# A change to a kernel

A Trainium2 kernel in raw Bass. Each change is traced through the code before it is run; then its result is given, and at the end why.

## The inputs

From the reference program:

~~~python
kernel_name = 'mk_conv_preact_d4_conv_nhwc128_r2_e324a9'
~~~

The reference program's inputs, by name, type and shape:

~~~text
x: float32 [1, 256, 256, 64]
L0_conv_mask: float32 [1, 256, 256]
L0_conv_norm_w: float32 [64]
L0_conv_norm_b: float32 [64]
L0_conv_w_left: float32 [64, 64]
L0_conv_w_right: float32 [64, 64]
L0_conv_w_lgate: float32 [64, 64]
L0_conv_w_rgate: float32 [64, 64]
L0_conv_w_ogate: float32 [64, 64]
L0_conv_onorm_w: float32 [64]
L0_conv_onorm_b: float32 [64]
L0_conv_w_out: float32 [64, 64]
L1_conv_norm_a: float32 [64]
L1_conv_norm_b: float32 [64]
L1_conv_Wl: float32 [64, 64]
L1_conv_bl: float32 [64]
L1_conv_Wr: float32 [64, 64]
L1_conv_br: float32 [64]
L1_conv_Wlg: float32 [64, 64]
L1_conv_blg: float32 [64]
L1_conv_Wrg: float32 [64, 64]
L1_conv_brg: float32 [64]
L1_conv_Wog: float32 [64, 64]
L1_conv_bog: float32 [64]
L1_conv_on_a: float32 [64]
L1_conv_on_b: float32 [64]
L1_conv_Wo: float32 [64, 64]
L1_conv_bo: float32 [64]
L2_conv_mask: float32 [1, 256, 256]
L2_conv_w_a_p: float32 [64, 64]
L2_conv_b_a_p: float32 [64]
L2_conv_w_a_g: float32 [64, 64]
L2_conv_b_a_g: float32 [64]
L2_conv_w_b_p: float32 [64, 64]
L2_conv_b_b_p: float32 [64]
L2_conv_w_b_g: float32 [64, 64]
L2_conv_b_b_g: float32 [64]
L2_conv_w_g: float32 [64, 64]
L2_conv_b_g: float32 [64]
L2_conv_w_z: float32 [64, 64]
L2_conv_b_z: float32 [64]
L2_conv_ln_in_scale: float32 [64]
L2_conv_ln_in_bias: float32 [64]
L2_conv_ln_out_scale: float32 [64]
L2_conv_ln_out_bias: float32 [64]
L3_conv_ln_in_g: float32 [64]
L3_conv_ln_in_b: float32 [64]
L3_conv_ln_out_g: float32 [64]
L3_conv_ln_out_b: float32 [64]
L3_conv_Wl: float32 [64, 64]
L3_conv_bl: float32 [64]
L3_conv_Wr: float32 [64, 64]
L3_conv_br: float32 [64]
L3_conv_Wo: float32 [64, 64]
L3_conv_bo: float32 [64]
L3_conv_Wlg: float32 [64, 64]
L3_conv_blg: float32 [64]
L3_conv_Wrg: float32 [64, 64]
L3_conv_brg: float32 [64]
L3_conv_Wog: float32 [64, 64]
L3_conv_bog: float32 [64]
~~~

## The kernel

This version passes the check below. Parts that the changes do not touch are left out, as marked.

~~~python
from contextlib import ExitStack
import concourse.bass as bass
from concourse import mybir
F32 = mybir.dt.float32
BF16 = mybir.dt.bfloat16
F16 = mybir.dt.float16
ALU = mybir.AluOpType
ACT = mybir.ActivationFunctionType
P = 128
N = 256
C = 64
HALF = 32
NT = N // P
BLK = 16
COLS = 2048
NCH = N * N // 2 // COLS
BANK = 512
EPS = 1e-5
GW = 2 * BANK
X_SCALE = 1024.0
W_SCALE = 1024.0
CREDIT = 64
LAYERS = [
    dict(k_is_b=True, masked=True, low=True, left_a=True, gate_first=True, div=1.0),
    dict(k_is_b=False, masked=False, low=False, left_a=False, gate_first=True, div=float(N)),
    dict(k_is_b=True, masked=True, low=False, left_a=True, gate_first=False, div=1.0),
    dict(k_is_b=False, masked=False, low=False, left_a=True, gate_first=False, div=1.0),
]
K_CENTER, K_MEAN, K_GROUP, K_IDENT, K_DROP, K_FIRST, K_KEEP, K_ONE, K_END = 0, 128, 256, 384, 512, 640, 768, 769, 770
W_CAT, W_BIAS, W_OUT, W_VEC, W_END = 0, 320, 640, 768, 773
V_NW, V_NB, V_OW, V_OB, V_BO = range(5)
class Sem:
    def __init__(self, handle):
        self.s, self.n = handle, CREDIT
    def past(self, n):
        return self.base + n
def pipeline(eng, rounds, per, *stages):
    for k in range(per):
        for run, lag in stages:
            if k >= lag:
                run(0, k - lag)
    with eng.Fori(1, rounds) as i:
        for k in range(per):
            for run, lag in stages:
                run(i if k >= lag else i - 1, (k - lag) % per)
    for k in range(max(lag for _, lag in stages)):
        for run, lag in stages:
            if k < lag:
                run(rounds - 1, per + k - lag)
def build(nc, x_in, masks, consts, params, out):
    ctx = ExitStack()
    with ctx:
        def sb(name, shape, dt=F32):
            return ctx.enter_context(nc.sbuf_tensor(name, shape, dt))
        sems = []
        def sem(name):
            s = Sem(ctx.enter_context(nc.semaphore(name)))
            sems.append(s)
            return s
        XT = nc.dram_tensor("XT", [NCH, P, COLS], F32).ap()
        XH = nc.dram_tensor("XH", [NCH, 2, P, COLS], F16).ap()
        XHA = nc.dram_tensor("XHA", [2, P, NT, N // 2, P], F16).ap()
        OS = nc.dram_tensor("OS", [NT, N // 16, 4, P, 256], F32).ap()
        OSL = nc.dram_tensor("OSL", [NT, N // 16, 4, P, 256], BF16).ap()
        LR = sb("LR", [P, NT, C, N])
# ... lines 66 to 68 left out
        class Arena:
            def __init__(self):
                self.at = 0
            def take(self, cols):
                v = flat[:, self.at:self.at + cols]
                self.at += cols
                assert self.at <= NT * C * N
                return v
        obuf = [sb(f"obuf{i}", [P, 16 * 256]) for i in range(2)]
# ... lines 78 to 101 left out
        banks = [ctx.enter_context(nc.psum_tensor(f"bank{i}", [P, GW], F32)) for i in range(4)]
        def bank(i):
            return banks[i // 2][:, (i % 2) * BANK:(i % 2 + 1) * BANK]
# ... lines 105 to 108 left out
        stored = [sem(f"stored{i}") for i in range(4)]
        prep = sem("prep")
        step = sem("step")
        enter_paired = sem("enter_paired")
# ... lines 113 to 122 left out
        centered_out = sem("centered_out")
        highs_ready = sem("highs_ready")
        lows_ready = sem("lows_ready")
# ... lines 126 to 150 left out
        def advance(*counts):
            for sem_, n in counts:
                sem_.n += n
        K = lambda c, rows=P: kst[0:rows, c:c + P]
        def vector_of(number):
            return lambda i, rows=P: prms[number % 2][0:rows, W_VEC + i:W_VEC + i + 1]
# ... lines 157 to 162 left out
            def _(sp):
                for s in sems:
                    sp.sem_inc(s.s, CREDIT)
                sp.dma_start(kst[:, :], consts).then_inc(prep.s, 16)
                load_parameters(sp, 0)
                sp.wait_ge(prep.s, prep.n + 48)
            @block.vector
            def _(dve):
                dve.memset(eps1[:, :], EPS)
                dve.memset(ones1[:, :], 1.0)
                dve.memset(epsx[:, :], EPS / X_SCALE ** 2)
        advance((prep, 48))
        def pair_chunk(dram, ut, vb):
            return dram[bass.ds(8 * ut, 8), :, bass.ds(vb * 256, 256)].rearrange("g p f -> p g f")
        def xh_chunk(n, part, rows, k_is_b):
            if k_is_b:
                return XH[bass.ds(n, 1), part, rows, :].rearrange("o p f -> p (o f)")
            return XHA[part, rows, :, bass.ds(8 * n, 8), :].rearrange("p t j a -> p t (j a)")
        def xh_cols(buf, k_is_b):
            return buf if k_is_b else buf.rearrange("p (t f) -> p t f", t=NT)
        def pair_cols(buf, q):
            return buf.rearrange("p (g f) -> p g f", g=8)[:, :, 64 * q:64 * q + 64]
        def by_b(buf, q):
            return buf.rearrange("p (j g r) -> p g j r", g=8, r=16)[:, :, 4 * q:4 * q + 4, :]
        def by_token_cols(buf, q):
            return pair_cols(buf, q).rearrange("p g (j r) -> p g j r", r=16)
        xt_chunks = [flat[:, h * COLS:(h + 1) * COLS] for h in range(2)]
        def load_xt_chunk(sp, n, h, k_is_b):
            if k_is_b:
                sp.dma_start(xt_chunks[h], XT[bass.ds(n, 1), :, :].rearrange("o p f -> p (o f)")) \
                    .then_inc(loaded[h].s, 16)
            else:
                sp.dma_start(xt_chunks[h].rearrange("p (g f) -> p g f", g=16),
                             XT[:, :, bass.ds(n * 128, 128)].rearrange("g p f -> p g f")) \
                    .then_inc(loaded[h].s, 16)
        def load_xh_chunk(sp, n, h, k_is_b):
            for s in range(2):
                for part in range(2):
                    sp.dma_start(xh_cols(xh_b[h][s][C * part:C * part + C, :], k_is_b),
                                 xh_chunk(n, part, slice(C * s, C * s + C), k_is_b)) \
                        .then_inc(landed[h].s, 16)
        def fold(number):
            prm, vec, wog, unscale = prms[number % 2], vector_of(number), wogs[number % 2], unscales[number % 2]
            wout_c, bias_c, late = wout_cs[number % 2], bias_cs[number % 2], not LAYERS[number]["gate_first"]
            w_cat, w_out = prm[0:C, W_CAT:W_CAT + 320], prm[:, W_OUT:W_OUT + P]
            most, scale = small[:, 8:9], small[:, 10:11]
# ... lines 209 to 224 left out
            def on_act(act):
                act.wait_ge(weights.s, weights.n + 2)
                act.activation(magnitudes, wproj, ACT.Abs).then_inc(weights.s, 1)
# ... lines 228 to 234 left out
            def copy(dve):
                dve.wait_ge(weights.s, weights.n + 1)
                dve.tensor_copy(wproj, bank(3)[:, 0:320]).then_inc(weights.s, 1)
            def greatest(dve):
                dve.wait_ge(weights.s, weights.n + 3)
                dve.reduce_max(most, magnitudes, mybir.AxisListType.X).then_inc(weights.s, 1)
# ... lines 241 to 258 left out
                dve.wait_ge(weights.s, weights.n + 13)
                dve.tensor_tensor(wlow[:, :], wproj, whigh[:, :], ALU.subtract).then_inc(weights.s, 1)
                dve.wait_ge(weights.s, weights.n + 14)
                for s in range(2):
                    for part, w in enumerate((whigh, wlow)):
                        dve.tensor_copy(wog[part][C * s:C * s + C, C * s:C * s + C],
                                        w[C * s:C * s + C, 256:320]).then_inc(weights.s, 1)
            return on_pe, on_act, start, copy, greatest, rest
        def advance_fold(number):
            advance((weights, 18), (folded, 4))
            if not LAYERS[number]["gate_first"]:
                advance((folded, 1), (late_folded, 3))
        ar = Arena()
        e_n = [ar.take(COLS) for _ in range(2)]
        e_x = [ar.take(COLS) for _ in range(2)]
        e_t = [ar.take(COLS) for _ in range(2)]
        x_nat = x_in.rearrange("o (t a) (s v) c -> t (o a) s (v c)", t=NT, s=2)
        def load_x(sp, h, n=None):
            ut, vb = (0, h) if n is None else n
            sp.dma_start(e_n[h].rearrange("p (s f) -> p s f", s=2),
                         x_nat[ut, :, :, bass.ds(vb * 1024, 1024)]).then_inc(loaded[h].s, 16)
        fold_pe, fold_act, fold_start, fold_copy, fold_greatest, fold_rest = fold(0)
        with nc.Block() as block:
            @block.sync
            def _(sp):
                for h in range(2):
                    load_x(sp, h)
            @block.tensor
            def _(pe):
                fold_pe(pe)
            @block.scalar
            def _(act):
                fold_act(act)
            @block.vector
            def _(dve):
                fold_start(dve)
                fold_copy(dve)
                fold_greatest(dve)
                fold_rest(dve)
        advance_fold(0)
        with nc.Block() as block:
            @block.sync
            def _(sp):
                with sp.Fori(1, NCH // 2) as i:
                    for h in range(2):
                        n = 2 * i + h
                        sp.wait_ge(enter_paired.s, enter_paired.n + n - 1)
                        sp.sem_inc(tick.s, 1)
                        load_x(sp, h, (i // 4, (2 * i + h) % 8))
            @block.tensor
            def _(pe):
                with pe.Fori(0, NCH // 2) as i:
                    for h in range(2):
                        pe.wait_ge(enter_paired.s, enter_paired.n + 2 * i + h + 1)
                        for q in range(4):
                            b = 4 * h + q
                            pe.wait_ge(enter_copied.s, enter_copied.n + 8 * i + b - 7)
                            for j in range(4):
                                last = pe.transpose(
                                    bank(b).rearrange("p (g j r) -> p g j r", g=8, j=4)[:, :, j, :],
                                    e_x[h][:, (4 * q + j) * P:(4 * q + j + 1) * P], K(K_IDENT))
                            last.then_inc(enter_turned.s, 1)
            @block.scalar
            def _(act):
                with act.Fori(0, NCH // 2) as i:
                    for h in range(2):
                        act.wait_ge(stored[h].s, stored[h].n + 16 * i)
                        act.wait_ge(enter_counted.s, enter_counted.n + 8 * i + 4 * h - 4)
                        for q in range(4):
                            act.wait_ge(enter_turned.s, enter_turned.n + 8 * i + 4 * h + q + 1)
                            act.activation(pair_cols(e_t[h], q),
                                           bank(4 * h + q).rearrange("p (g f) -> p g f", g=8),
                                           ACT.Copy).then_inc(enter_copied.s, 1)
                        act.wait_ge(enter_copied.s, enter_copied.n + 8 * i + 4 * h + 4)
                        ut, vb = i // 4, (2 * i + h) % 8
                        act.dma_start(pair_chunk(XT, ut, vb), e_t[h].rearrange("p (g f) -> p g f", g=8)) \
                            .then_inc(stored[h].s, 16)
            @block.vector
            def _(dve):
                def pair(i, k):
                    if k % 4 == 0:
                        h = k // 4
                        dve.wait_ge(loaded[h].s, loaded[h].n + 16 * i + 16)
                        dve.wait_ge(enter_turned.s, enter_turned.n + 8 * i + k - 4)
                        dve.tensor_copy(e_x[h].rearrange("p (v s c) -> p s v c", s=2, c=C),
                                        e_n[h].rearrange("p (s v c) -> p s v c", s=2, c=C)) \
                            .then_inc(enter_paired.s, 1)
                def count(i, k):
                    dve.wait_ge(enter_copied.s, enter_copied.n + 8 * i + k + 1)
                    dve.bn_stats(stats[:, bass.ds(8 * i + k, 1), :].rearrange("p o f -> p (o f)"),
                                 pair_cols(e_t[k // 4], k % 4)).then_inc(enter_counted.s, 1)
                pipeline(dve, NCH // 2, 8, (pair, 0), (count, 4))
        advance((loaded[0], 8 * NCH), (loaded[1], 8 * NCH), (stored[0], 8 * NCH), (stored[1], 8 * NCH),
                (enter_paired, NCH), (enter_turned, 4 * NCH), (enter_copied, 4 * NCH), (enter_counted, 4 * NCH))
        def prepare(number, layer):
            mean, var = small[:, 0:1], small[:, 1:2]
            dev, second, logarithm, a, b, cb = (small[:, i:i + 1] for i in range(2, 8))
            with nc.Block() as block:
                @block.sync
                def _(sp):
                    for h in range(4):
                        sp.wait_ge(stored[h].s, stored[h].n)
                    for h in range(2):
                        load_xt_chunk(sp, h, h, layer["k_is_b"])
                @block.tensor
                def _(pe):
                    pe.wait_ge(step.s, step.n + 1)
                    pe.matmul(bank(0)[:, 0:1], K(K_GROUP), mean, start=True, stop=True).then_inc(step.s, 1)
                    pe.wait_ge(step.s, step.n + 4)
                    pe.matmul(bank(1)[:, 0:1], K(K_GROUP), second, start=True, stop=True).then_inc(step.s, 1)
                    pe.wait_ge(step.s, step.n + 8)
                    pe.matmul(bank(2)[:, 0:1], K(K_CENTER), b, start=True, stop=True).then_inc(step.s, 1)
                @block.scalar
                def _(act):
                    act.preload_act_table_set("natural_log_exp_and_others")
                    act.wait_ge(step.s, step.n + 5)
                    act.activation(logarithm, bank(1)[:, 0:1], ACT.Ln, bias=eps1[:, :]).then_inc(step.s, 1)
                    act.wait_ge(step.s, step.n + 6)
                    act.activation(a, logarithm, ACT.Exp, scale=-0.5).then_inc(step.s, 1)
                @block.vector
                def _(dve):
                    dve.bn_aggr(small[:, 0:2], stats[:, :, :].rearrange("p t f -> p (t f)")).then_inc(step.s, 1)
                    dve.wait_ge(step.s, step.n + 2)
                    dve.tensor_tensor(dev, mean, bank(0)[:, 0:1], ALU.subtract).then_inc(step.s, 1)
                    dve.wait_ge(step.s, step.n + 3)
                    dve.scalar_tensor_tensor(second, dev, dev, var, ALU.mult, ALU.add).then_inc(step.s, 1)
                    dve.wait_ge(step.s, step.n + 7)
                    dve.tensor_scalar(b, bank(0)[:, 0:1], a, -1.0, ALU.mult, ALU.mult).then_inc(step.s, 1)
                    dve.tensor_scalar(cen[:, :], K(K_CENTER), a, None, ALU.mult).then_inc(step.s, 1)
                    dve.wait_ge(step.s, step.n + 10)
                    dve.tensor_copy(cb, bank(2)[:, 0:1]).then_inc(step.s, 1)
            advance((step, 11))
        def norm(number, layer):
            ar = Arena()
            assert ar.at == 0 and ar.take(2 * COLS) is not None
            xa = xt_chunks
            high, low = ([ar.take(COLS // 2).bitcast(F16), v[:, :, :].rearrange("p t n -> p (t n)").bitcast(F16)]
                         for v in (sum1, sum2))
            sq, yc, lnv, rs = ([ar.take(GW) for _ in range(k)] for k in (2, 4, 2, 4))
            cb, k_is_b = small[:, 7:8], layer["k_is_b"]
            keep, one = kst[:, K_KEEP:K_KEEP + 1], kst[:, K_ONE:K_ONE + 1]
            with nc.Block() as block:
                @block.sync
                def _(sp):
                    def store(n, h):
                        sp.wait_ge(lows_ready.s, lows_ready.n + 2 * n + 2)
                        sp.sem_inc(tick.s, 1)
                        for part, v in enumerate((high[h], low[h])):
                            sp.dma_start(xh_chunk(n, part, slice(0, P), k_is_b), xh_cols(v, k_is_b)) \
                                .then_inc(stored[h].s, 16)
                    def load_next(i, k):
                        sp.wait_ge(centered.s, centered.n + 4 * i + 2 * k + 2)
                        sp.sem_inc(tick.s, 1)
                        load_xt_chunk(sp, 2 * i + k + 2, k, k_is_b)
                    pipeline(sp, NCH // 2 - 1, 2, (load_next, 0), (lambda i, k: store(2 * i + k, k), 1))
                    for h in range(2):
                        sp.wait_ge(stored[h].s, stored[h].n + 64)
                    for h in range(2):
                        load_xh_chunk(sp, h, h, k_is_b)
                    for h in range(2):
                        store(NCH - 2 + h, h)
                    for h in range(2, 4):
                        load_xh_chunk(sp, h, h, k_is_b)
                    sp.wait_ge(stored[0].s, stored[0].n + 16 * NCH)
                @block.tensor
                def _(pe):
                    def center(i, k):
                        h, t = divmod(k, 2)
                        if t == 0:
                            pe.wait_ge(loaded[h].s, loaded[h].n + 16 * i + 16)
                        pe.wait_ge(centered_out.s, centered_out.n + 4 * i + k - 1)
                        for u in range(2):
                            at = 2 * t + u
                            cols = xa[h][:, at * BANK:(at + 1) * BANK] if k_is_b else \
                                xa[h].rearrange("p (g j r) -> p j g r", g=16, j=8)[
                                    :, 4 * (at % 2):4 * (at % 2) + 4, 8 * (at // 2):8 * (at // 2) + 8, :]
                            last = pe.matmul(banks[k % 2][:, u * BANK:(u + 1) * BANK], cen[:, :], cols,
                                             start=True, stop=True)
                        last.then_inc(centered.s, 1)
                    def vary(i, k):
                        pe.wait_ge(squared.s, squared.n + 4 * i + k + 1)
                        pe.wait_ge(logged.s, logged.n + 4 * i + k - 1)
                        for u in range(2):
                            last = pe.matmul(banks[2 + k % 2][:, u * BANK:(u + 1) * BANK], K(K_MEAN),
                                             sq[k % 2][:, u * BANK:(u + 1) * BANK], start=True, stop=True)
                        last.then_inc(variance.s, 1)
                    pipeline(pe, NCH // 2, 4, (center, 0), (vary, 1))
                @block.scalar
                def _(act):
                    def square(i, k):
                        act.wait_ge(centered.s, centered.n + 4 * i + k + 1)
                        act.wait_ge(variance.s, variance.n + 4 * i + k - 1)
                        act.activation(sq[k % 2], banks[k % 2][:, :], ACT.Square, bias=cb).then_inc(squared.s, 1)
                    def root(i, k):
                        act.wait_ge(variance.s, variance.n + 4 * i + k + 1)
                        act.wait_ge(rooted.s, rooted.n + 4 * i + k - 1)
                        act.activation(lnv[k % 2], banks[2 + k % 2][:, :], ACT.Ln, bias=epsx[:, :],
                                       scale=1.0 / X_SCALE ** 2).then_inc(logged.s, 1)
                        act.wait_ge(logged.s, logged.n + 4 * i + k + 1)
                        act.wait_ge(normed.s, normed.n + 4 * i + k - 3)
                        act.activation(rs[k], lnv[k % 2], ACT.Exp, scale=-0.5).then_inc(rooted.s, 1)
                    act.preload_act_table_set("natural_log_exp_and_others")
                    pipeline(act, NCH // 2, 4, (square, 0), (root, 1))
                @block.gpsimd
                def _(pool):
                    def multiply(i, k):
                        pool.wait_ge(rooted.s, rooted.n + 4 * i + k + 1)
                        pool.wait_ge(centered_out.s, centered_out.n + 4 * i + k + 1)
                        pool.tensor_tensor(yc[k], yc[k], rs[k], ALU.mult).then_inc(normed.s, 1)
                    pipeline(pool, NCH // 2, 4, (multiply, 0))
                @block.vector
                def _(dve):
                    def copy_out(i, k):
                        dve.wait_ge(squared.s, squared.n + 4 * i + k + 1)
                        dve.wait_ge(lows_ready.s, lows_ready.n + 4 * i + k - 3)
                        dve.tensor_scalar(yc[k], banks[k % 2][:, :], cb, keep, ALU.add, ALU.mult) \
                            .then_inc(centered_out.s, 1)
                    def split(i, k):
                        h, cols = k // 2, slice((k % 2) * GW, (k % 2 + 1) * GW)
                        dve.wait_ge(normed.s, normed.n + 4 * i + k + 1)
                        if k % 2 == 0:
                            dve.wait_ge(stored[h].s, stored[h].n + 32 * i)
                        dve.tensor_scalar(high[h][:, cols], yc[k], one, None, ALU.add).then_inc(highs_ready.s, 1)
                        dve.wait_ge(highs_ready.s, highs_ready.n + 4 * i + k + 1)
                        dve.scalar_tensor_tensor(low[h][:, cols], yc[k], one, high[h][:, cols],
                                                 ALU.add, ALU.subtract).then_inc(lows_ready.s, 1)
                    pipeline(dve, NCH // 2, 4, (copy_out, 0), (split, 2))
            advance((loaded[0], 8 * NCH), (loaded[1], 8 * NCH), (stored[0], 16 * NCH), (stored[1], 16 * NCH),
                    (centered, 2 * NCH), (variance, 2 * NCH), (squared, 2 * NCH), (logged, 2 * NCH),
                    (rooted, 2 * NCH), (normed, 2 * NCH), (centered_out, 2 * NCH), (highs_ready, 2 * NCH),
                    (lows_ready, 2 * NCH))
        def project(number, layer, half):
            k_is_b, masked = layer["k_is_b"], layer["masked"]
            dest = LRb if layer["low"] else LR
            gate, unscale = msg if masked else sig, unscales[number % 2]
            by_vector, by_pool = (1, 5), (0, 2, 3, 4, 6, 7)
            def where(n, g):
                if k_is_b:
                    return g // 4, 16 * n + 4 * (g % 4)
                return g // 2 % 2, P * (g // 4) + 8 * n + 4 * (g % 2)
            with nc.Block() as block:
                @block.sync
                def _(sp):
                    for h in range(2):
                        sp.wait_ge(stored[h].s, stored[h].n)
                    if half == 1:
                        for h in range(2, 4):
                            load_xh_chunk(sp, h, h, k_is_b)
                    with sp.Fori(1, NCH // 4) as i:
                        for h in range(4):
                            n = 4 * i + h
                            sp.wait_ge(projected.s, projected.n + 8 * n - 24)
                            sp.sem_inc(tick.s, 1)
                            load_xh_chunk(sp, n, h, k_is_b)
                @block.tensor
                def _(pe):
                    with pe.Fori(0, NCH // 4) as i:
                        for h in range(4):
                            pe.wait_ge(landed[h].s, landed[h].n + 64 * i + 64)
                            for g in range(8):
                                pe.wait_ge(products_ready.s, products_ready.n + 32 * i + 8 * h + g - 7)
                                for j in range(4):
                                    x = xh_b[h][g // 4]
                                    if k_is_b:
                                        tokens = x.rearrange("p (b r) -> p b r", r=16)[:, :, 4 * (g % 4) + j]
                                    else:
                                        tokens = x[:, (4 * (g % 4) + j) * P:(4 * (g % 4) + j + 1) * P]
                                    for part, w in enumerate((whigh, wlow)):
                                        last = pe.matmul(bank(g)[:, j * P:(j + 1) * P], tokens,
                                                         w[:, half * P:(half + 1) * P], start=part == 0, stop=part == 1)
                                last.then_inc(projected.s, 1)
                @block.scalar
                def _(act):
                    act.preload_act_table_set("sigmoid_and_others")
                    with act.Fori(0, NCH // 4) as i:
                        for h in range(4):
                            for g in range(8):
                                group = 32 * i + 8 * h + g
                                act.wait_ge(projected.s, projected.n + group + 1)
                                if not masked:
                                    act.wait_ge(products_ready.s, products_ready.n + group - 7)
                                elif g in by_vector:
                                    act.wait_ge(gate_masked_v.s, gate_masked_v.n + 2 * (4 * i + h) + by_vector.index(g) - 1)
                                else:
                                    act.wait_ge(gates_masked.s, gates_masked.n + 6 * (4 * i + h) + by_pool.index(g) - 5)
                                act.activation(sig[g], bank(g).rearrange("p (m c) -> p c m", m=4)[:, C:, :],
                                               ACT.Sigmoid, scale=unscale).then_inc(gates_ready.s, 1)
                if masked:
                    @block.gpsimd
                    def _(pool):
                        with pool.Fori(0, NCH // 4) as i:
                            for h in range(4):
                                for g in by_pool:
                                    group = 32 * i + 8 * h + g
                                    kt, m = where(4 * i + h, g)
                                    pool.wait_ge(gates_ready.s, gates_ready.n + group + 1)
                                    pool.wait_ge(products_ready.s, products_ready.n + group - 7)
                                    pool.tensor_tensor(msg[g], sig[g],
                                                       mask_sb[:, kt, bass.ds(m, 4)].unsqueeze(1).broadcast_to([P, C, 4]),
                                                       ALU.mult).then_inc(gates_masked.s, 1)
                @block.vector
                def _(dve):
                    with dve.Fori(0, NCH // 4) as i:
                        for h in range(4):
                            for g in range(8):
                                group = 32 * i + 8 * h + g
                                kt, m = where(4 * i + h, g)
                                if masked and g + 1 in by_vector:
                                    kt_v, m_v = where(4 * i + h, g + 1)
                                    dve.wait_ge(gates_ready.s, gates_ready.n + group + 2)
                                    dve.wait_ge(products_ready.s, products_ready.n + group - 6)
                                    dve.tensor_tensor(msg[g + 1], sig[g + 1],
                                                      mask_sb[:, kt_v, bass.ds(m_v, 4)].unsqueeze(1).broadcast_to([P, C, 4]),
                                                      ALU.mult).then_inc(gate_masked_v.s, 1)
                                if not masked:
                                    dve.wait_ge(gates_ready.s, gates_ready.n + group + 1)
                                elif g in by_vector:
                                    dve.wait_ge(gate_masked_v.s, gate_masked_v.n + 2 * (4 * i + h) + by_vector.index(g) + 1)
                                else:
                                    dve.wait_ge(gates_masked.s, gates_masked.n + 6 * (4 * i + h) + by_pool.index(g) + 1)
                                dve.scalar_tensor_tensor(dest[:, kt, :, bass.ds(m, 4)],
                                                         bank(g).rearrange("p (m c) -> p c m", m=4)[:, 0:C, :],
                                                         unscale, gate[g], ALU.mult, ALU.mult) \
                                    .then_inc(products_ready.s, 1)
            advance(*((landed[h], 16 * NCH) for h in range(4)), (projected, 8 * NCH), (gates_ready, 8 * NCH),
                    (products_ready, 8 * NCH))
            if masked:
                advance((gates_masked, 6 * NCH), (gate_masked_v, 2 * NCH))
        def contract(number, layer, half):
            low = layer["low"]
            src = LRb if low else LR
# ... lines 590 to 594 left out
            with nc.Block() as block:
                @block.tensor
                def _(pe):
                    for e, (piece, g) in enumerate(parts):
                        cq, ut = divmod(piece, 2)
                        if e >= 4:
                            pe.wait_ge(copied.s, copied.n + e - 3)
                        for c in range(4):
                            ch = 16 * cq + 4 * g + c
                            for kt in range(NT):
                                last = pe.matmul(banks[e % 4][:, c * N:(c + 1) * N],
                                                 src[:, kt, off_a + ch, ut * P:(ut + 1) * P],
                                                 src[:, kt, off_b + ch, :], start=kt == 0, stop=kt == NT - 1)
                        last.then_inc(contracted.s, 1)
                @block.scalar
                def _(act):
                    for e, (piece, g) in enumerate(parts):
                        if piece >= 2 and g == 0:
                            act.wait_ge(stored[piece % 2].s, stored[piece % 2].n + 16)
                            act.wait_ge(summed.s, summed.n + 4 * 4 * (piece - 1))
                        act.wait_ge(contracted.s, contracted.n + e + 1)
                        act.activation(by_channel[piece % 2][:, 4 * g:4 * g + 4, :, :],
                                       banks[e % 4][:, :].rearrange("p (c v r) -> p c v r", c=4, r=16),
                                       ACT.Copy).then_inc(copied.s, 1)
                        act.wait_ge(copied.s, copied.n + e + 1)
                        if e >= 2:
                            act.wait_ge(summed.s, summed.n + 4 * (e - 1))
                        act.activation(squares[e % 2][:, :].rearrange("p (c v r) -> p c v r", c=4, r=16),
                                       by_channel[piece % 2][:, 4 * g:4 * g + 4, :, :],
                                       ACT.Square).then_inc(squares_ready.s, 1)
                @block.vector
                def _(dve):
                    if half == 0:
                        dve.memset(sum1[:, :, :], 0.0).then_inc(sums_cleared.s, 1)
                        dve.memset(sum2[:, :, :], 0.0).then_inc(sums_cleared.s, 1)
                        dve.wait_ge(sums_cleared.s, sums_cleared.n + 2)
                    for e, (piece, g) in enumerate(parts):
                        ut = piece % 2
                        for two in range(2):
                            if two == 0:
                                dve.wait_ge(copied.s, copied.n + e + 1)
                            if e or two:
                                dve.wait_ge(summed.s, summed.n + 4 * e + 2 * two - 1)
                            dve.tensor_tensor(sum1[:, ut, :].rearrange("p (c v r) -> p c v r", c=2, r=16),
                                              sum1[:, ut, :].rearrange("p (c v r) -> p c v r", c=2, r=16),
                                              by_channel[piece % 2][:, 4 * g + 2 * two:4 * g + 2 * two + 2, :, :],
                                              ALU.add).then_inc(summed.s, 1)
                            if two == 0:
                                dve.wait_ge(squares_ready.s, squares_ready.n + e + 1)
                            if e or two:
                                dve.wait_ge(summed.s, summed.n + 4 * e + 2 * two)
                            dve.tensor_tensor(sum2[:, ut, :], sum2[:, ut, :],
                                              squares[e % 2][:, 2 * two * N:2 * (two + 1) * N],
                                              ALU.add).then_inc(summed.s, 1)
                @block.sync
                def _(sp):
                    if half == 1 and number + 1 < len(LAYERS):
                        load_parameters(sp, number + 1)
                    for piece in range(4):
                        cq, ut = divmod(piece, 2)
                        if half == 0 and piece == 3:
                            sp.wait_ge(stored[0].s, stored[0].n + 32)
                            sp.wait_ge(summed.s, summed.n + 4 * 4 * 3)
                            for h in range(2):
                                load_xh_chunk(sp, h, h, layer["k_is_b"])
                        sp.wait_ge(copied.s, copied.n + 4 * (piece + 1))
                        sp.dma_start((OSL if low else OS)[ut, :, 2 * half + cq, :, :].rearrange("v p f -> p v f"),
                                     hold[piece % 2].rearrange("p (v f) -> p v f", v=16)) \
                            .then_inc(stored[piece % 2].s, 16)
                    sp.wait_ge(stored[0].s, stored[0].n + 32)
                    if half == 1 and number + 1 < len(LAYERS):
                        sp.wait_ge(prep.s, prep.n + (32 if LAYERS[number + 1]["masked"] else 16))
            if half == 1 and number + 1 < len(LAYERS):
                advance((prep, 32 if LAYERS[number + 1]["masked"] else 16))
# ... lines 669 to 671 left out
        ar = Arena()
# ... lines 673 to 675 left out
        F_IN = ar.at
        def at(i, h):
            return i // 2, (4 * i + h) % 8
        def tall(v):
            return v.rearrange("p (g f) -> p g f", g=8)
# ... lines 681 to 698 left out
        def load_xt(sp, layer, i, h):
            ut, vb = at(i, h)
            sp.dma_start(tall(fin_xt[h]), pair_chunk(XT, ut, vb)).then_inc(loaded_xt[h].s, 16)
        def moments(number, layer):
# ... lines 703 to 707 left out
            with nc.Block() as block:
                @block.sync
                def _(sp):
                    for h in range(2):
                        load_xh(sp, layer, 0, h)
                    sp.wait_ge(stored[1].s, stored[1].n)
                    for h in range(4):
                        load_os(sp, layer, 0, h)
                        if h >= 2:
                            load_xh(sp, layer, 0, h)
                        load_xt(sp, layer, 0, h)
                @block.tensor
                def _(pe):
                    if more:
                        fold_pe(pe)
                @block.vector
                def _(dve):
                    at = [0]
                    def then(ins):
                        at[0] += 1
                        ins.then_inc(step.s, 1)
                        dve.wait_ge(step.s, step.n + at[0])
                    if more:
                        fold_start(dve)
                    then(dve.memset(epso[:, :], EPS * layer["div"] ** 2))
                    then(dve.tensor_tensor(s1[0], s1[0], s1[1], ALU.add))
                    then(dve.tensor_scalar(s1[0], s1[0], 1.0 / C, None, ALU.mult))
                    if more:
                        fold_copy(dve)
                    then(dve.tensor_tensor(s2[0], s2[0], s2[1], ALU.add))
                    then(dve.tensor_tensor(s1[1], s1[0], s1[0], ALU.mult))
                    if more:
                        fold_greatest(dve)
                    then(dve.scalar_tensor_tensor(s2[0], s2[0], 1.0 / C, s1[1], ALU.mult, ALU.subtract))
                    dve.tensor_scalar(s2[0], s2[0], 0.0, None, ALU.max).then_inc(step.s, 1)
                    if more:
                        fold_rest(dve)
                @block.scalar
                def _(act):
                    act.preload_act_table_set("natural_log_exp_and_others")
                    if more:
                        fold_act(act)
                    act.wait_ge(step.s, step.n + 7)
                    act.activation(s2[1], s2[0], ACT.Ln, bias=epso[:, :]).then_inc(step.s, 1)
                    act.wait_ge(step.s, step.n + 8)
                    act.activation(s2[0], s2[1], ACT.Exp, scale=-0.5).then_inc(step.s, 1)
# ... lines 754 to 756 left out
        def finish(number, layer):
            low, gate_first, end = layer["low"], layer["gate_first"], number == len(LAYERS) - 1
            k_is_b = layer["k_is_b"]
            ar = Arena()
            ar.take(F_IN)
            xi, xh, o_f = fin_xt, fin_xh, fin_low if low else fin_os
            nrm = [ar.take(COLS) for _ in range(2)]
            gated = [ar.take(BANK) for _ in range(4)]
            xo, nat = ([o[:, c * COLS:(c + 1) * COLS] for o in obuf] for c in range(2))
            if not end:
                xo, nat = xo + nat, None
            depth = len(xo)
# ... lines 769 to 774 left out
            fed, taken, aff_used = (gated_ready, x_ready, gated_ready) if gate_first else (scaled, gated_ready, out_projected)
            os_read = mean_off if gate_first else normalized
            PO, GL, AL, CL, TB, TBA = (3, 3, 5, 6, 0, 0) if gate_first else (2, 4, 0, 6, 5, 4)
            rounds = NCH // 4
            def token(t, i, k):
                h, q = divmod(k, 4)
# ... lines 781 to 786 left out
            def by_token(v):
                return v.rearrange("p (g j r) -> p g j r", g=8, j=4)
            with nc.Block() as block:
                @block.sync
                def _(sp):
                    def store(i, h):
                        ut, vb = at(i, h)
                        if end:
                            sp.wait_ge(tokens_ready.s, tokens_ready.n + 16 * i + 4 * h + 4)
                            sp.sem_inc(tick.s, 1)
                            sp.dma_start(out_nat[bass.ds(ut, 1), :, :, bass.ds(vb * 1024, 1024)]
                                         .rearrange("t a s f -> a (t s) f"),
                                         nat[h % 2].rearrange("p (s f) -> p s f", s=2)).then_inc(stored[h % 2].s, 16)
                        else:
                            sp.wait_ge(x_ready.s, x_ready.n + 16 * i + 4 * h + 4)
                            sp.sem_inc(tick.s, 1)
                            sp.dma_start(pair_chunk(XT, ut, vb), tall(xo[h])).then_inc(stored[h].s, 16)
                    def next_inputs(i, h):
                        sp.wait_ge(os_read.s, os_read.n + 16 * i + 4 * h + 4)
                        sp.sem_inc(tick.s, 1)
                        load_os(sp, layer, i + 1, h)
                        sp.wait_ge(gate_projected.s, gate_projected.n + 16 * i + 4 * h + 4)
                        sp.sem_inc(tick.s, 1)
                        load_xh(sp, layer, i + 1, h)
                    def next_x(i, h):
                        sp.wait_ge(x_ready.s, x_ready.n + 16 * i + 4 * h + 4)
                        sp.sem_inc(tick.s, 1)
                        load_xt(sp, layer, i + 1, h)
                        store(i, h)
                    pipeline(sp, rounds - 1, 4, (next_inputs, 0), (next_x, 1))
                    for h in range(4):
                        store(rounds - 1, h)
                    if end:
                        for h in range(2):
                            sp.wait_ge(stored[h].s, stored[h].n + 8 * NCH)
                @block.tensor
                def _(pe):
                    def turn(i, k):
                        h, q = divmod(k, 4)
                        tile = 16 * i + k
                        pe.wait_ge(normalized.s, normalized.n + tile + 1)
                        pe.wait_ge(scaled.s, scaled.n + tile - 1)
                        for j in range(4):
                            last = pe.transpose(by_token(bank(k % 2))[:, :, j, :],
                                                nrm[h % 2][:, (4 * q + j) * P:(4 * q + j + 1) * P], K(K_IDENT))
                        last.then_inc(turned.s, 1)
                    def out_gate(i, k):
                        h, q = divmod(k, 4)
                        if q == 0:
                            pe.wait_ge(loaded_xh[h].s, loaded_xh[h].n + 32 * i + 32)
                        pe.wait_ge(gate_ready.s, gate_ready.n + 16 * i + k - 1)
                        for w, part in ((0, 0), (0, 1), (1, 0)):
                            x = xh[h][part]
                            last = pe.matmul(bank(2 + k % 2), wog[w][:, :], pair_cols(x, q) if k_is_b else by_b(x, q),
                                             start=(w, part) == (0, 0), stop=w == 1)
                        last.then_inc(gate_projected.s, 1)
                    def project_out(i, k):
                        tile = 16 * i + k
                        pe.wait_ge(fed.s, fed.n + tile + 1)
                        pe.wait_ge(taken.s, taken.n + tile - 1)
                        pe.matmul(bank(4 + k % 2), w_out, (gated if gate_first else aff)[k % 4],
                                  start=True, stop=True).then_inc(out_projected.s, 1)
                    def turn_back(i, k):
                        h, q = divmod(k, 4)
                        tile = 16 * i + k
                        pe.wait_ge(x_ready.s, x_ready.n + tile + 1)
                        pe.wait_ge(tokens_ready.s, tokens_ready.n + tile - 1)
                        for j in range(4):
                            last = pe.transpose(bank(6 + k % 2)[:, j * P:(j + 1) * P],
                                                xo[h % depth][:, (4 * q + j) * P:(4 * q + j + 1) * P], K(K_IDENT))
                        last.then_inc(turned_back.s, 1)
                    pipeline(pe, rounds, 16, (turn, 0), (out_gate, 0), (project_out, PO),
                             *([(turn_back, TB)] if end else []))
                @block.scalar
                def _(act):
                    def scale_shift(i, k):
                        tile = 16 * i + k
                        act.wait_ge(turned.s, turned.n + tile + 1)
                        act.wait_ge(aff_used.s, aff_used.n + tile - 3)
                        if gate_first:
                            act.activation(aff[k % 4], bank(k % 2), ACT.Identity, bias=vec(V_OB),
                                           scale=vec(V_OW)).then_inc(scaled.s, 1)
                        else:
                            act.activation(aff[k % 4], bank(k % 2), ACT.Copy).then_inc(scaled.s, 1)
                    def sigmoid(i, k):
                        tile = 16 * i + k
                        act.wait_ge(gate_projected.s, gate_projected.n + tile + 1)
                        act.wait_ge(gated_ready.s, gated_ready.n + tile - 3)
                        act.activation(og[k % 4], bank(2 + k % 2), ACT.Sigmoid, scale=unscale).then_inc(gate_ready.s, 1)
                    def back(i, k):
                        h, q = divmod(k, 4)
                        if q == 0:
                            act.wait_ge(stored[h % 2].s, stored[h % 2].n + 32 * i + 16 * (h // 2))
                        act.wait_ge(turned_back.s, turned_back.n + 16 * i + k + 1)
                        act.activation(nat[h % 2].rearrange("p (s v c) -> p v s c", s=2, c=C)[:, 4 * q:4 * q + 4, :, :],
                                       bank(6 + k % 2).rearrange("p (j s c) -> p j s c", j=4, s=2),
                                       ACT.Copy).then_inc(tokens_ready.s, 1)
                    act.preload_act_table_set("sigmoid_and_others")
                    pipeline(act, rounds, 16, (scale_shift, 0), (sigmoid, 0), *([(back, TBA)] if end else []))
                @block.gpsimd
                def _(pool):
                    def normalize(i, k):
                        pool.wait_ge(mean_off.s, mean_off.n + 16 * i + k + 1)
                        pool.tensor_tensor(tile_of(n_v, k), tile_of(n_v, k), token(sum2, i, k), ALU.mult) \
                            .then_inc(normalized.s, 1)
                    def add(i, k):
                        h, q = divmod(k, 4)
                        if q == 0:
                            pool.wait_ge(loaded_xt[h].s, loaded_xt[h].n + 16 * i + 16)
                            if not end:
                                pool.wait_ge(stored[h].s, stored[h].n + 16 * i)
                        if end:
                            pool.wait_ge(turned_back.s, turned_back.n + 16 * i + k - 7)
                        else:
                            pool.wait_ge(stats_taken.s, stats_taken.n + 16 * i + k - 15)
                        pool.wait_ge(gated_ready.s, gated_ready.n + 16 * i + k + 1)
                        pool.tensor_tensor(by_b(xo[h % depth], q) if end else by_token_cols(xo[h % depth], q),
                                           by_token(gated[k % 4]), by_token_cols(xi[h], q),
                                           ALU.add).then_inc(x_ready.s, 1)
                    if gate_first:
                        pipeline(pool, rounds, 16, (normalize, 0))
                    else:
                        pipeline(pool, rounds, 16, (add, 0))
                @block.vector
                def _(dve):
                    def center(i, k):
                        if k % 4 == 0:
                            dve.wait_ge(landed[k // 4].s, landed[k // 4].n + 32 * i + 32)
                        dve.wait_ge(turned.s, turned.n + 16 * i + k - 7)
                        dve.tensor_tensor(tile_of(n_v, k), tile_of(o_v, k), token(sum1, i, k), ALU.subtract) \
                            .then_inc(mean_off.s, 1)
                    def normalize(i, k):
                        if k % 4 == 0:
                            dve.wait_ge(landed[k // 4].s, landed[k // 4].n + 32 * i + 32)
                        dve.wait_ge(turned.s, turned.n + 16 * i + k - 7)
                        dve.tensor_tensor(tile_of(n_v, k), tile_of(o_v, k), token(sum2, i, k), ALU.mult) \
                            .then_inc(normalized.s, 1)
                    def gate(i, k):
                        tile = 16 * i + k
                        dve.wait_ge(scaled.s, scaled.n + tile + 1)
                        dve.wait_ge(gate_ready.s, gate_ready.n + tile + 1)
                        dve.wait_ge(out_projected.s, out_projected.n + tile - 3)
                        dve.tensor_tensor(gated[k % 4], aff[k % 4], og[k % 4], ALU.mult).then_inc(gated_ready.s, 1)
                    def add(i, k):
                        h, q = divmod(k, 4)
                        if q == 0:
                            dve.wait_ge(loaded_xt[h].s, loaded_xt[h].n + 16 * i + 16)
                            dve.wait_ge(stored[h].s, stored[h].n + 16 * i)
                        dve.wait_ge(out_projected.s, out_projected.n + 16 * i + k + 1)
                        dve.scalar_tensor_tensor(pair_cols(xo[h % depth], q), tall(bank(4 + k % 2)), vec(V_BO),
                                                 pair_cols(xi[h], q), ALU.add, ALU.add).then_inc(x_ready.s, 1)
                    def gate_late(i, k):
                        tile = 16 * i + k
                        dve.wait_ge(out_projected.s, out_projected.n + tile + 1)
                        dve.wait_ge(gate_ready.s, gate_ready.n + tile + 1)
                        dve.wait_ge(x_ready.s, x_ready.n + tile - 3)
                        dve.scalar_tensor_tensor(gated[k % 4], bank(4 + k % 2), bias_c, og[k % 4],
                                                 ALU.add, ALU.mult).then_inc(gated_ready.s, 1)
                    def count(i, k):
                        h, q = divmod(k, 4)
                        dve.wait_ge(x_ready.s, x_ready.n + 16 * i + k + 1)
                        dve.bn_stats(stats[:, bass.ds(16 * i + k, 1), :].rearrange("p o f -> p (o f)"),
                                     pair_cols(xo[h % depth], q)).then_inc(stats_taken.s, 1)
                    if gate_first:
                        pipeline(dve, rounds, 16, (center, 0), (gate, GL), (add, AL), (count, CL))
                    elif end:
                        pipeline(dve, rounds, 16, (normalize, 0), (gate_late, GL))
                    else:
                        pipeline(dve, rounds, 16, (normalize, 0), (gate_late, GL), (count, CL))
# ... lines 956 to 968 left out
        for number, layer in enumerate(LAYERS):
# ... lines 970 to 1011 left out
def kernel(**inputs):
# ... lines 1013 to 1037 left out
    aps = [nc.dram_tensor(name, v.shape, F32, kind="ExternalInput").ap() for name, v in arrays.items()]
    out = nc.dram_tensor("out", a["x"].shape, F32, kind="ExternalOutput").ap()
# ... lines 1040 to 1042 left out
~~~

## The check

Each version is built for the chip and then run in the instruction-level simulator with its race detector on. The run must end, and the outputs must be finite and agree with the reference within bounds. A version can fail by a data race, a semaphore race, a deadlock, NaN or inf, wrong values, a read of memory that it has not written, or a refusal by the build. The simulator fills memory that was never written with NaN and refuses most reads of bytes that still belong to an earlier tile.

## Change 1, to the kernel above

~~~diff
--- before.py
+++ after.py
@@ -305,6 +305,11 @@
                         sp.wait_ge(enter_paired.s, enter_paired.n + n - 1)
                         sp.sem_inc(tick.s, 1)
                         load_x(sp, h, (i // 4, (2 * i + h) % 8))
+                for h in range(2):
+                    sp.wait_ge(stored[h].s, stored[h].n + 64)
+                for h in range(2):
+                    sp.wait_ge(enter_paired.s, enter_paired.n + NCH - 1 + h)
+                    load_xt_chunk(sp, h, h, LAYERS[0]["k_is_b"])
             @block.tensor
             def _(pe):
                 with pe.Fori(0, NCH // 2) as i:
@@ -354,12 +359,6 @@
             mean, var = small[:, 0:1], small[:, 1:2]
             dev, second, logarithm, a, b, cb = (small[:, i:i + 1] for i in range(2, 8))
             with nc.Block() as block:
-                @block.sync
-                def _(sp):
-                    for h in range(4):
-                        sp.wait_ge(stored[h].s, stored[h].n)
-                    for h in range(2):
-                        load_xt_chunk(sp, h, h, layer["k_is_b"])
                 @block.tensor
                 def _(pe):
                     pe.wait_ge(step.s, step.n + 1)
@@ -406,6 +405,8 @@
                         for part, v in enumerate((high[h], low[h])):
                             sp.dma_start(xh_chunk(n, part, slice(0, P), k_is_b), xh_cols(v, k_is_b)) \
                                 .then_inc(stored[h].s, 16)
+                    for h in range(4):
+                        sp.wait_ge(stored[h].s, stored[h].n)
                     def load_next(i, k):
                         sp.wait_ge(centered.s, centered.n + 4 * i + 2 * k + 2)
                         sp.sem_inc(tick.s, 1)
@@ -413,12 +414,10 @@
                     pipeline(sp, NCH // 2 - 1, 2, (load_next, 0), (lambda i, k: store(2 * i + k, k), 1))
                     for h in range(2):
                         sp.wait_ge(stored[h].s, stored[h].n + 64)
-                    for h in range(2):
-                        load_xh_chunk(sp, h, h, k_is_b)
-                    for h in range(2):
-                        store(NCH - 2 + h, h)
-                    for h in range(2, 4):
-                        load_xh_chunk(sp, h, h, k_is_b)
+                    load_xh_chunk(sp, 0, 0, k_is_b)
+                    store(NCH - 2, 0)
+                    load_xh_chunk(sp, 1, 1, k_is_b)
+                    store(NCH - 1, 1)
                     sp.wait_ge(stored[0].s, stored[0].n + 16 * NCH)
                 @block.tensor
                 def _(pe):
@@ -457,7 +456,6 @@
                         act.wait_ge(logged.s, logged.n + 4 * i + k + 1)
                         act.wait_ge(normed.s, normed.n + 4 * i + k - 3)
                         act.activation(rs[k], lnv[k % 2], ACT.Exp, scale=-0.5).then_inc(rooted.s, 1)
-                    act.preload_act_table_set("natural_log_exp_and_others")
                     pipeline(act, NCH // 2, 4, (square, 0), (root, 1))
                 @block.gpsimd
                 def _(pool):
@@ -499,11 +497,12 @@
             with nc.Block() as block:
                 @block.sync
                 def _(sp):
-                    for h in range(2):
-                        sp.wait_ge(stored[h].s, stored[h].n)
                     if half == 1:
-                        for h in range(2, 4):
-                            load_xh_chunk(sp, h, h, k_is_b)
+                        sp.wait_ge(stored[1].s, stored[1].n)
+                    for h in range(2, 4):
+                        load_xh_chunk(sp, h, h, k_is_b)
+                    if half == 0:
+                        sp.wait_ge(stored[1].s, stored[1].n)
                     with sp.Fori(1, NCH // 4) as i:
                         for h in range(4):
                             n = 4 * i + h
@@ -814,6 +813,12 @@
                         load_xt(sp, layer, i + 1, h)
                         store(i, h)
                     pipeline(sp, rounds - 1, 4, (next_inputs, 0), (next_x, 1))
+                    if not end:
+                        for h in range(4):
+                            sp.wait_ge(stored[h].s, stored[h].n + 48)
+                        for h in range(2):
+                            sp.wait_ge(os_read.s, os_read.n + 16 * (rounds - 1) + 4 * h + 4)
+                            load_xt_chunk(sp, h, h, LAYERS[number + 1]["k_is_b"])
                     for h in range(4):
                         store(rounds - 1, h)
                     if end:
~~~

### Trace

1. The hunks, in order.
- Enter, SP tail: after the Fori, new waits `stored[h]` >= +64 and `enter_paired` >= +15+h, then `load_xt_chunk(sp, h, h, ...)` into `xt_chunks[h]`, incrementing `loaded[h]`.
- `prepare`: the whole sync block goes, that is the four waits `stored[h].n` and the two XT loads.
- `norm`, SP head: the four `stored[h].n` waits reappear before `load_next`.
- `norm`, SP tail: order becomes load 0, store 14, load 1, store 15; loads 2 and 3 leave.
- `norm`, ACT: the preload goes.
- `project`: loads 2 and 3 run for both halves; only `stored[1]` is waited on, before them in half 1 and after them in half 0.
- `finish`, SP: for a layer that is not the end, waits `stored[h]` >= +48 and `os_read`, then two XT loads before the last stores.

2. Enter: does the new load read XT rows already landed? NCH = 256*256/2/2048 = 16. Layer 0 has `k_is_b=True`, so the loads read XT[0] and XT[1]. Stores use `pair_chunk(XT, ut, vb)` with ut = i // 4, so rows 0..7 come from i = 0..3, with vb = 0..7 over both h. Each `stored[h]` gains 16 per i, 64 after i = 3. ACT waits `stored[h].n + 16 * i` before it refills `e_t[h]`, so only one store per semaphore is in flight and 64 means four complete stores. Later stores, i = 4..7, have ut = 1 and write rows 8..15. The read is covered by the +64 wait.

3. Enter: is the destination free? `xt_chunks[h]` is `flat[:, h*2048:(h+1)*2048]`, the same columns as `e_n[h]`, the arena's first two takes. The last reader of `e_n[0]` is `pair` for n = 14, increment 15 of `enter_paired`; of `e_n[1]`, n = 15, increment 16. The waits ask for 15 and 16. Those pairs followed `loaded[h]` >= 16*7+16 = 128, so the extra +16 cannot meet an enter wait early. In `norm`, `loaded[h].n` is advanced by 8*16 = 128, and `center` asks for +16, exactly the new load. `enter_paired` closes this place.

4. `prepare`: which waits went with the removed block? They were `sp.wait_ge(stored[h].s, stored[h].n)` for h in 0..3. At layer 0 the bases stand after `(stored[0], 8 * NCH)`, that is 128 past enter's start. They held until the eighth store from each `e_t[h]` had landed, and the end of that block put `norm` behind them. Enter itself waits to 64 on SP and to 16*7 = 112 on ACT at i = 7; no engine there waits for 128. The stores of i = 7 can thus be in flight after enter ends. The relocated waits are in `norm`, on SP only.

5. Who reuses the bytes of `e_t`? Enter's arena gives `e_n` columns 0..4095, `e_x` 4096..8191, `e_t[0]` 8192..10239 and `e_t[1]` 10240..12287. In `norm`, 2*COLS are skipped; `high[0]` is 4096..5119, `low[0]` 5120..6143, `sq` 6144..8191, and `yc` four takes of 1024: 8192..12287. So `yc[0]` and `yc[1]` are `e_t[0]`, and `yc[2]` and `yc[3]` are `e_t[1]`. All are columns of the same `flat`.

6. Does something order DVE's first `yc` write after the last `e_t` stores? `copy_out(0, 0)` waits `squared` >= +1 and `lows_ready` >= -3. `squared` comes from ACT after `centered` >= +1; `centered` comes from PE after `loaded[0]` >= +16. That load was issued by SP in enter after `stored` >= +64, four stores of eight, and `enter_paired`. None of these follows 128. The `prepare` chain is `step` on DVE, PE and ACT, with no DMA wait. SP's new waits in `norm` gate `load_next` and the stores, neither of which precedes the first `copy_out`.

7. Could DVE's own wait come early enough? `split` has `dve.wait_ge(stored[h].s, stored[h].n + 32 * i)`, for i = 0 exactly the missing value. The pipeline is `(copy_out, 0), (split, 2)`: at k = 0 `copy_out(0)`, at k = 1 `copy_out(1)`, at k = 2 `copy_out(2)` and only then `split(0)`. Thus `yc[0]` and `yc[1]` over `e_t[0]`, and `yc[2]` over `e_t[1]`, are written before DVE waits on either `stored`. For `e_t[1]` the wait is at `split(0, 2)`, after all four writes.

8. Might the end of a block drain DMAs? The printed code ends blocks with explicit waits, such as `sp.wait_ge(prep.s, prep.n + 48)` and, in `norm`, `sp.wait_ge(stored[0].s, stored[0].n + 16 * NCH)`, where `high[0]` and `low[0]` lie in `flat`. The Trainium skill's DMA page states that the ordering available is the completion semaphore: only the full increment shows the transfer done. Issue by ACT does not complete the read of `e_t`. So the last enter stores read columns 8192..12287 with nothing ordering them before DVE's overwrite. The elapsed time of `prepare` may separate them in practice, but is not an order.

9. `norm` tail: are loads 0 and 1 covered? Each stored chunk adds 32, so +64 covers chunks 0 and 2 on `stored[0]` and 1 and 3 on `stored[1]`; `split` waits `32 * i` before reuse, so the count cannot run ahead. Store 14 waits `lows_ready` >= 30 and store 15 >= 32, neither fed by the loads. No cycle forms.

10. `project`: in half 0 chunks 2 and 3 are read, whose stores SP already saw through +64 in `norm`. `stored[1].n` is still met before the Fori that reaches chunk 15; `stored[0]` was waited on at `norm`'s end. Half 1 waits `stored[1]` first, and `contract` ended with `stored[0]`. Landing counts are unchanged at 64 per trip. The layout of `xh_b` is left out; the loads only move later.

11. The removed preload: `prepare` loads `natural_log_exp_and_others` directly before, and `norm` uses Square, Ln and Exp. The skill's ScalarE page says the back end puts a load before each activation that needs one, so no wrong table follows.

12. `finish`: rounds = 4; +48 is stores i = 0..2. For `k_is_b=False` the loads read columns 0..255 of all rows, vb = 0, written by h = 0 at i = 0 and 2. For True they read rows 0..7, ut = 0, i = 0 and 1. The remaining stores, i = 3, have ut = 1 and vb = 4..7, disjoint from both. `add` paces the stores by `stored[h].n + 16 * i`. Their sources are `obuf` slices, so the `yc` question does not recur at later layers. `os_read` at 48+4 and 48+8 does not depend on the last stores. Which fin buffers occupy columns 0..4095 is left out.

13. Weighing: the count waits close the early XT loads. The open place is steps 5 to 8, enter's last `e_t` stores against `copy_out` into `yc` at layer 0, unordered on every schedule since the removed waits guarded it. Whether timing hides it from the detector is the remaining doubt. The forecast is a data race.

Verdict before the run: it fails with a data race (chance of passing: 22 in 100).

### Result

The version failed with a data race.

~~~text
RaceCondition: Single-core race (core 0)
WRITE(LR) without proper synchronization with prior op READ(LR) that updates stored0 to 192, but this WRITE only waited on stored0 >= 176. The prior op is SDMA packets on HWDGE queue of Activation (qActDynamicHW) engines 0,1,2,3,4,5,6,7,8,9,10,11,12,13,14,15 (#14 on engine 0).
Prior Instruction I-371 : ACT DMACopy out=[dt.float32@XT_set:R[Activation_tmp_369][[2048, 128], [262144, 8], [1, 256]], R64[Activation_bcreg1_lo:Activation_bcreg1_hi]] in=[dt.float32@LR_set+8192:[[32768, 128], [256, 8], [1, 256]], R64[Activation_bcreg1_lo:Activation_bcreg1_hi]] queue=qActDynamicHW mode=Copy oob_is_err=True cce_op=AluOpType.bypass single_packet=False ant_dge_precooked=True  update:S[stored0]+=16
Current Instruction I-968 : DVE TensorScalarPtr wait:S[lows_ready]>=61 out=[dt.float32@LR_set+8192:[[32768, 128], [1, 1024]]] in=[dt.float32@bank0_set:[[1024, 128], [1, 1024]], dt.float32@small_set+7:[[16, 128], [1, 1]], dt.float32@kst_set+768:[[770, 128], [1, 1]]] op0=AluOpType.add reverse0=False op1=AluOpType.mult reverse1=False apply_transpose=False is_tensor_scalar_addr=False is_scalar_tensor_tensor=False is_tensor_tensor_scan=False negate_second_output=False  update:S[centered_out]++1
~~~

## Trying a fix

Steps 6 and 7 found this fault. I-371 is enter's last store from `e_t[0]`, bringing `stored0` to 64 + 128 = 192; 176 is ACT's wait at i = 7. I-968 is `copy_out(0, 0)`, waiting `lows_ready` >= 64 - 3 = 61 and writing `yc[0]` at column 8192.

~~~diff
--- before.py
+++ after.py
@@ -481,4 +481,6 @@
                         dve.scalar_tensor_tensor(low[h][:, cols], yc[k], one, high[h][:, cols],
                                                  ALU.add, ALU.subtract).then_inc(lows_ready.s, 1)
+                    for h in range(2):
+                        dve.wait_ge(stored[h].s, stored[h].n)
                     pipeline(dve, NCH // 2, 4, (copy_out, 0), (split, 2))
             advance((loaded[0], 8 * NCH), (loaded[1], 8 * NCH), (stored[0], 16 * NCH), (stored[1], 16 * NCH),
~~~

DVE now waits for both full store counts before any `yc` write, covering `e_t[0]` and `e_t[1]`; the early loads stay. All counted stores are already issued, and new ones need `lows_ready` from DVE, so neither a deadlock nor an uncounted racing increment arises. What remains is the early load in `finish`: the buffers in columns 0..4095, and whether `loaded_xt` shares semaphores with `loaded`, are left out and may hide a second fault. Chance of passing: 77 in 100.

The patched version passed the check.

The run confirms that DVE's two waits close the reported pair; it was not run on a chip. They cure the fault and keep the early loads, giving up the overlap of enter's last stores with the first `copy_out` calls. The wait on `stored[1]` comes before `yc[0]`, though only `yc[2]` and `yc[3]` need it, and both repeat at later layers, whose `xo` lies in `obuf`. The same waits in `prepare` would also do.

## Why change 1 failed

A completion count protects a DMA's source bytes only from a write that has a path to the full count, by its own engine's wait or through another engine's. Before the change, the sync block of `prepare` waited for `stored[h].n`, and the end of that block put all of `norm` behind it. The moved waits stand on SP and gate nothing before the first `copy_out`.

On a chip nothing orders the DMA's read before DVE's write: the Trainium skill's DMA page gives the completion semaphore as the ordering available. A late store could send the centred values that `copy_out` writes, or the normalised ones that follow, into XT; the time `prepare` takes may usually hide it. Not run on a chip.

The trace in hindsight. The forecast was right. Steps 4 to 8 decided it and hold. One clause of step 12 is false: with `k_is_b=True` the two early loads read XT[0] and XT[1], rows 0 and 1, not rows 0..7; both lie in the rows stored at i = 0 and 1, so its conclusion stands. Step 13's doubt, whether timing would hide the pair from the detector, is settled: it was reported. Step 12 left the fin buffers' columns open and step 10 the layout of `xh_b`, because those lines are left out; the patched version keeps those lines and the early loads, and shows no fault there under this check. The message names only `stored0`; the same overlap of `e_t[1]` with `yc[2]` and `yc[3]` follows from the printed lines and is closed by the second wait.

To carry over. When a completion wait is moved from one block to a single engine of a later block, list every engine there that writes the DMA's source bytes or touches its destination bytes, under whatever name, and find for each a path to the full count, by its own wait or through another engine's.
